# A change to a kernel

A Trainium2 kernel in raw Bass. Each change is traced through the code before it is run; then its result is given, and at the end why.

## The inputs

From the reference program:

~~~python
kernel_name = 'mk_recurrent_d1_jaxref_r4_88aa77'
~~~

The reference program's inputs, by name, type and shape:

~~~text
L0_attn_x_bld: float32 [4, 1024, 256]
L0_attn_Wq: float32 [256, 16, 64]
L0_attn_Wkv_down: float32 [256, 64]
L0_attn_Wk_up: float32 [64, 16, 64]
L0_attn_Wv_up: float32 [64, 16, 64]
L0_attn_Wout: float32 [16, 64, 256]
L0_ffn_wqkv: float32 [2, 256, 1536]
L0_ffn_q_scale: float32 [2, 64]
L0_ffn_k_scale: float32 [2, 64]
L0_ffn_wo: float32 [2, 512, 256]
L0_ffn_ln_g: float32 [2, 256]
L0_ffn_ln_b: float32 [2, 256]
L0_ffn_w1: float32 [2, 256, 1364]
L0_ffn_b1: float32 [2, 1364]
L0_ffn_w2: float32 [2, 682, 256]
L0_ffn_b2: float32 [2, 256]
~~~

## The kernel

This version passes the check below. Parts that the changes do not touch are left out, as marked.

~~~python
from contextlib import ExitStack
import itertools
import numpy as np
import concourse.bass as bass
from concourse import mybir
F32 = mybir.dt.float32
F32R = mybir.dt.float32r
ALU = mybir.AluOpType
ACT = mybir.ActivationFunctionType
AX_X = mybir.AxisListType.X
AX_XY = mybir.AxisListType.XY
P = 128
B, N, D = 4, 1024, 256
KD = D // P
NT = N // P
# ... lines 16 to 20 left out
TZ = 2
# ... lines 22 to 24 left out
DH = 64
LH = 8
LP = LH // 2
INNER = LH * DH
DEPTH = 2
# ... lines 30 to 33 left out
GH = 16
GP = GH // 2
# ... lines 36 to 39 left out
SQ = 32
def rows_of(j):
    return HW if j < HT - 1 else HREM
def rotary_tables():
# ... lines 44 to 50 left out
    scale = np.power(base[None, :], power[:, None]).astype(f)
# ... lines 52 to 54 left out
def semaphores(nc, ctx, prefix, names):
    return {n: ctx.enter_context(nc.semaphore(prefix + n)) for n in names.split()}
def clear(nc, sems):
    with nc.Block() as block:
        @block.gpsimd
        def _(pool):
            for sem in sems.values():
                pool.sem_clear(sem)
def forget(pool, sems):
    for sem in sems.values():
# ... lines 65 to 84 left out
def stage_front(nc, x, A, G, xnorm, turns, kept, ident, eps, small, wqkv, ps):
    (wqkv_d, q_scale, k_scale, wo, ln_g, ln_b, w1, b1, w2, b2, rot) = A
# ... lines 87 to 91 left out
    with ExitStack() as ctx:
        sb = lambda n, sh, dt=F32: ctx.enter_context(nc.sbuf_tensor(n, sh, dt))
        s = semaphores(nc, ctx, "f_", "x_in0 x_in1 x_in2 x_in3 stats moments dev rstd xn xnT copied load rot_in w_in0 w_in1 w_in2 w_in3 "
                       "whi wlo zero masked scaled tab tq tk turned g g_out o o_out g_in turns0 turns1 xn_out0 "
                       "xn_out1 xn_out2 xn_out3 gq go")
        late = "tab copied load g_out o_out whi wlo turns0 turns1 gq go xn_out0 xn_out1 xn_out2 xn_out3".split()
        over, last = ({n: sem for n, sem in s.items() if (n in late) == some} for some in (False, True))
# ... lines 99 to 117 left out
        NB = KD * NC
        with nc.Block() as block:
            @block.sync
            def _(sp):
                def tokens(b):
                    sp.dma_start(xtok[:, b, :, :], x[b].rearrange("(t p) d -> p t d", p=P)).then_inc(s[f"x_in{b}"], 16)
# ... lines 124 to 171 left out
            def _(dve):
                def moments(b):
                    dve.wait_ge(s[f"x_in{b}"], 16)
                    for t in range(NT):
                        dve.bn_stats(bst[:, b, t, :], xtok[:, b, t, :]).then_inc(s["stats"], 1)
                    for t in range(NT):
                        dve.wait_ge(s["stats"], NT * b + t + 1)
                        dve.bn_aggr(mv[:, b, t, :], bst[:, b, t, :]).then_inc(s["moments"], 1)
                def norms(b):
# ... lines 181 to 183 left out
                    for t in range(NT):
                        dve.tensor_scalar(xtok[:, b, t, :], xtok[:, b, t, :], mv[:, b, t, 0:1], rstd[:, b, t:t + 1],
                                          ALU.subtract, ALU.mult).then_inc(s["xn"], 1)
# ... lines 187 to 196 left out
                dve.tensor_scalar(qsc[:, :, 0, :], qsc[:, :, 0, :], 8.0, None, ALU.mult).then_inc(s["scaled"], 1)
# ... lines 198 to 208 left out
            def _(pool):
                pool.memset(mask[:, :], 0.0).then_inc(s["zero"], 1)
                pool.wait_ge(s["scaled"], 1)
# ... lines 212 to 229 left out
            def _(pe):
                def tokens(b):
                    for kt in range(KD):
                        for c in range(NC):
                            if b:
                                pe.wait_ge(s["copied"], NB * (b - 1) + kt * NC + c + 1)
                            for t in range(TC):
                                g = c * TC + t
                                pe.wait_ge(s["xn"], NT * b + g + 1)
# ... lines 239 to 281 left out
            def _(act):
                def deviations(b):
                    act.wait_ge(s["moments"], NT * (b + 1))
# ... lines 285 to 299 left out
                def queries():
                    for k in range(KD):
                        for a in range(2):
                            i = 2 * k + a
                            act.wait_ge(s["g"], i + 1)
                            act.activation(gq_s[:, k, :].rearrange("p (j a n) -> p j a n", j=GP, a=2)[:, :, a, :],
                                           ps[:, 4 + i, :].rearrange("p (j n) -> p j n", j=GP), ACT.Copy,
                                           scale=DH ** -0.5).then_inc(s["g_out"], 1)
# ... lines 308 to 325 left out
class Flow:
    PIECES, FIRST = 12, 4
    TILES = ("load", "split", "proj", "norm", "val", "turn", "scores", "share", "scale", "blocks", "move", "weigh", "divide")
# ... lines 329 to 359 left out
        at = self.DUE[engine][kind]
# ... lines 361 to 365 left out
    def events(self, engine):
        found = []
        for kind, at in self.DUE[engine].items():
            if kind == "bring":
                some = [(kind, n) for n in range(self.FIRST, DEPTH * self.PIECES)]
            else:
                some = [(kind, n) for n in range(self.T if kind in self.TILES else self.Q)]
                if isinstance(at, tuple):
                    some = [e + (i,) for e in some for i in range(len(at))]
# ... lines 375 to 378 left out
        self.bank, self.before = {}, {}
# ... lines 380 to 394 left out
def layers(nc, hold, ahead, A, small, wqkv_parts, turns, xnorm, mid, state, ident, ones, eps, ps):
    (wqkv, q_scale, k_scale, wo, ln_g, ln_b, w1, b1, w2, b2, rot) = A
    b1c, b2c, lg, lb, mask = (small[n] for n in ("b1", "b2", "lg", "lb", "mask"))
    flow = Flow()
    T, Q, PIECES, FIRST = flow.T, flow.Q, flow.PIECES, flow.FIRST
    H2, NV, NA, NP, HALF = DH // 2, 5, 3, 2, 3 * INNER // 2
    NB, MOVED = P // SQ, 16 * (P // SQ) ** 2
    with ExitStack() as ctx:
# ... lines 403 to 421 left out
        mx = sb("l_mx", [P, 2, 2, 4])
        sm = sb("l_sm", [P, 2, 2, 4])
        rl = sb("l_rl", [P, 2, 2, 4])
        PP = sb("l_pp", [P, NP, 4, 2 * P])
        BT = sb("l_bt", [P, NB, 2, 4, 2, SQ])
        PT = sb("l_pt", [P, 2, NB, 2, 4, 2, SQ])
# ... lines 428 to 452 left out
        heads = lambda ap: ap.rearrange("p k (h d) -> p k h d", h=LH)
# ... lines 454 to 486 left out
        with nc.Block() as block:
            @block.sync
            def _(sp):
                def load(g):
# ... lines 491 to 495 left out
                    if l:
                        sp.wait_ge(s["out"], 16 * ((g - B * NT) // TC + 1))
                    first = 1 if t == 0 else 0
                    sp.dma_start(xt[:, g % 2, 0, :], src[:, 0, t * P:(t + 1) * P]).then_inc(s[f"x_in{g % 2}"], 16)
                    sp.dma_start(xt[:, g % 2, 1, first:P], src[:, 1, t * P - 1 + first:(t + 1) * P - 1]
                                 ).then_inc(s[f"x_in{g % 2}"], 16)
# ... lines 502 to 521 left out
                def move(g):
                    sp.wait_ge(s["blocks"], 2 * (g + 1))
                    if g >= 2:
                        sp.wait_ge(s["pv"], g - 1)
                    for i in range(NB):
                        for j in range(NB):
                            sp.dma_start(PT[j * SQ:(j + 1) * SQ, g % 2, i, :, :, :, :],
                                         BT[i * SQ:(i + 1) * SQ, j, :, :, :, :]).then_inc(s[f"pt{g % 2}"], 16)
                def store(q):
# ... lines 531 to 554 left out
            def _(pe):
# ... lines 556 to 578 left out
                def scores(g, h, bank):
# ... lines 580 to 592 left out
                    last.then_inc(s["sc"], 1)
                def weigh(g, bank):
# ... lines 595 to 606 left out
                    last.then_inc(s["pv"], 1)
                def project(q, bank):
                    pe.wait_ge(s["clo"], TC * (q + 1))
                    if q % (B * NC) == 0:
                        pe.wait_ge(s["wlo"], cut(PIECES * (q // (B * NC)) + 5))
                    for m in range(KD):
                        f = slice(m * P, (m + 1) * P)
                        three(pe, ps[:, bank + m, :], [(Wo_hi[:, k, f], Wo_lo[:, k, f], ch[:, k, :], cl[:, k, :])
                                                       for k in range(LP)]).then_inc(s["wo"], 1)
# ... lines 616 to 681 left out
            def _(act):
                act.preload_act_table_set("natural_log_exp_and_others")
                def split(g):
                    act.wait_ge(s[f"x_in{g % 2}"], 32 * (g // 2 + 1))
                    act.wait_ge(s["xz"], g // NT + 1)
                    if g >= 2:
                        act.wait_ge(s["vp"], g - 1)
                        act.wait_ge(s["qk"], g - 1)
                    act.activation(xh[:, g % 2, :, :], xt[:, g % 2, :, :], ACT.Copy).then_inc(s["xhi"], 1)
# ... lines 691 to 695 left out
                def norms(g):
# ... lines 697 to 701 left out
                    act.activation(rn0[:, g % 2, :], lnq[:, g % 2, :], ACT.Exp, scale=-0.5).then_inc(s["rn0"], 1)
                def val(g, bank):
                    act.wait_ge(s["vp"], g + 1)
                    if g >= NV:
                        act.wait_ge(s["pv"], g - NV + 2)
                    act.activation(vv[:, g % NV, :], ps[:, bank, :], ACT.Copy).then_inc(s["v"], 1)
                def turn(g, bank):
                    act.wait_ge(s["turn"], g + 1)
                    if g >= 2:
                        act.wait_ge(s["sc"], 2 * (g - 1))
                    act.activation(Kh[:, both(g), :, :].rearrange("p i j n -> p i (j n)"), ps[:, bank:bank + 2, :],
                                   ACT.Copy).then_inc(s["qkhi"], 1)
                def exps(g, h, bank):
                    i, n = 2 * g + h, width(g)
                    if i >= NP:
                        act.wait_ge(s["blocks"], i - NP + 1)
                    if g >= 2:
                        act.wait_ge(s["rl"], i - 3)
                    for a in range(2):
                        for jj in range(2):
                            at = 2 * a + jj
                            act.wait_ge(s["mx"], 4 * i + 2 * a + 2)
                            act.activation(PP[:, i % NP, at, 0:n], ps[:, bank + a, jj * 2 * P:jj * 2 * P + n], ACT.Exp,
                                           bias=mx[:, g % 2, h, at:at + 1], scale=-1.0, accum_out=sm[:, g % 2, h, at:at + 1]
                                           ).then_inc(s["ex"], 1)
                def divide(g, bank):
                    act.wait_ge(s["pv"], g + 1)
                    if g // TC:
                        act.wait_ge(s["wo"], KD * (g // TC))
                    act.activation(ch[:, :, g % TC * P:(g % TC + 1) * P], ps[:, bank, :].rearrange("p (j q) -> p j q", j=LP),
                                   ACT.Copy).then_inc(s["chi"], 1)
# ... lines 733 to 737 left out
                def deviate(q, bank):
# ... lines 739 to 745 left out
                    act.activation(vr[:, :], vl[:, :], ACT.Exp, scale=-0.5).then_inc(s["vr"], 1)
# ... lines 747 to 762 left out
                def gate(q, j):
# ... lines 764 to 794 left out
            def _(dve):
                def bring(n):
                    l, p = n // PIECES, n % PIECES
                    dve.wait_ge(s[f"w_in{n % 2}"], landed(n))
                    if l:
                        sem, value = (("vp", B * NT) if p < 4 else ("wo", KD * B * NC) if p < 6 else
                                      ("upa", HT * B * NC) if p < 10 else ("dn", HT * B * NC))
                        dve.wait_ge(s[sem], value)
                        if p < 4:
                            dve.wait_ge(s["qk"], B * NT)
# ... lines 805 to 833 left out
                def largest(g, h, bank):
# ... lines 835 to 839 left out
                    dve.wait_ge(s["sc"], i + 1)
                    if g >= 2:
                        dve.wait_ge(s["ex"], 4 * (i - 3))
                    for a in range(2):
                        for jj in range(2):
                            at = 2 * a + jj
                            block_ = ps[:, bank + a, jj * 2 * P:jj * 2 * P + n]
                            dve.tensor_tensor_reduce(block_, block_, mk, -1.0, BIG, ALU.add, ALU.min,
                                                     mx[:, g % 2, h, at:at + 1]).then_inc(s["mx"], 1)
                def share(g, h):
                    i = 2 * g + h
                    dve.wait_ge(s["ex"], 4 * (i + 1))
                    if g >= 2:
                        dve.wait_ge(s["scaled"], i - 3)
                    dve.reciprocal(rl[:, g % 2, h, :], sm[:, g % 2, h, :]).then_inc(s["rl"], 1)
                def blocks(g, h):
                    i, n = 2 * g + h, width(g)
                    dve.wait_ge(s["scaled"], i + 1)
# ... lines 858 to 861 left out
                    dve.transpose(BT[:, :, h, :, 0:n // P, :].rearrange("p j a r q -> p a r j q"),
                                  PP[:, i % NP, :, 0:n].rearrange("p a (r j q) -> p a r j q", j=NB, q=SQ)
                                  ).then_inc(s["blocks"], 1)
                def divide(g, bank):
                    dve.wait_ge(s["chi"], g + 1)
                    cols = slice(g % TC * P, (g % TC + 1) * P)
                    dve.tensor_tensor(cl[:, :, cols], ps[:, bank, :].rearrange("p (j q) -> p j q", j=LP), ch[:, :, cols],
                                      ALU.subtract).then_inc(s["clo"], 1)
                def residual(q, bank):
                    dve.wait_ge(s["xw_in"], 16 * (q + 1))
                    for k in range(KD):
                        dve.wait_ge(s["wo"], KD * q + k + 1)
# ... lines 874 to 940 left out
            def _(pool):
                def split(g):
                    pool.wait_ge(s["xhi"], g + 1)
                    pool.tensor_tensor(xl[:, g % 2, :, :], xt[:, g % 2, :, :], xh[:, g % 2, :, :], ALU.subtract
                                       ).then_inc(s["xlo"], 1)
                    if g + 2 < T and leads(g + 2):
                        pool.wait_ge(s["xlo"], g + 1)
                        pool.memset(xt[:, g % 2, 1, 0:1], 0.0).then_inc(s["xz"], 1)
# ... lines 949 to 965 left out
                def scale(g, h):
                    i, n = 2 * g + h, width(g)
                    pool.wait_ge(s["rl"], i + 1)
                    view = PP[:, i % NP, :, 0:n]
                    pool.tensor_tensor(view, view, rl[:, g % 2, h, :].unsqueeze(2).to_broadcast([P, 4, n]), ALU.mult
                                       ).then_inc(s["scaled"], 1)
# ... lines 972 to 980 left out
                def gate(q, j):
# ... lines 982 to 986 left out
                pool.memset(BT[:, :, :, :, :, :], 0.0).then_inc(s["blank"], 1)
                for e in flow.program["pool"]:
                    if e[0] == "split":
                        split(e[1])
                    elif e[0] == "norm":
                        norms(e[1])
                    elif e[0] == "scale":
                        scale(e[1], e[2])
                    elif e[0] == "var":
                        deviate(e[1])
                    elif e[0] == "gate":
                        gate(e[1], e[2])
    return s
def stage_g(nc, s, over, first_in, room, x, kept, xnorm, state, out, ident, ps):
    with ExitStack() as ctx:
        sb = lambda n, sh, dt=F32: ctx.enter_context(nc.sbuf_tensor(n, sh, dt))
        two = lambda n, sh: (sb(n + "_hi", sh, F32R), sb(n + "_lo", sh, F32R))
        room(ctx)
        weights = two("g_wq", [P, KD, GH * DH]) + two("g_wo", [P, GP, D]) + two("g_wk", [P, KD, 2 * DH])
        consts = (sb("g_eye", [P, 2, P], F32R), sb("g_cut", [P, 2, P], F32R))
        attend_g(nc, s, over, first_in, x, xnorm, state, out, ident, ps, weights, consts)
# ... lines 1008 to 1023 stand in the diff
    def __init__(self):
        self.units = [(b, t, r) for b in range(B) for c in range(NZ) for r in range(4 if c * TZ >= self.LONG else 2)
                      for t in range(c * TZ, (c + 1) * TZ)]
        self.pairs, self.first, self.start, now = [], [], [], 0.0
        self.chunk, self.used, self.heads = [None] * (Z + 1), {}, [0]
        for u, (b, t, r) in enumerate(self.units):
            z = (b * NT + t) // TZ
            if self.chunk[z] is None:
                self.chunk[z] = len(self.pairs)
            self.first.append(len(self.pairs))
            for p in range(self.count(u)):
# ... lines 1035 to 1037 left out
                self.heads.append(self.heads[-1] + self.wide(t))
                now += self.COST[t]
        self.first.append(len(self.pairs))
# ... lines 1041 to 1043 left out
        for k, (u, p) in enumerate(self.pairs):
            if self.units[u][1] in (4, 5):
                self.thirds[k] = len(self.thirds) + 1
        self.unit_of = [self.pairs[k][0] for k in self.chunk[:Z]] + [len(self.units)]
        K, U = len(self.pairs), len(self.units)
        heads = [(k, a) for k in range(K) for a in range(self.heads[k + 1] - self.heads[k])]
        apart = [(k, a) for k, a in heads if a == 0 or self.apart(k)]
        some = [(k, a) for k, a in heads if a == 0 or self.long(k)]
        events = {"scores": [e for k in range(K) for e in self.steps(k)], "share": [("share", k) for k in range(K)],
                  "exp": [("exp", k, a) for k, a in heads], "scale": [("scale", k) for k in range(K)],
                  "largest": [("largest", k, a) for k, a in apart], "blocks": [("blocks", k, a) for k, a in some],
                  "weigh": [("weigh", u, i) for u in range(U) for i in range(2 if self.units[u][1] else 1)],
                  "query": [("query", z, i) for z in range(Z) for i in range(GP // 2)],
                  "wout": [("wout", z, m) for z in range(Z) for m in range(KD)],
# ... lines 1058 to 1083 left out
    def rank(self, engine, event):
        kind, n = event[:2]
        at = self.RANK[engine][kind]
        if kind in ("scores", "share", "exp", "scale", "largest", "blocks"):
            return self.start[n] + at
        if kind in ("weigh", "evacuate", "divide", "move"):
            return self.start[self.first[n + 1] - 1] + at
        if kind in ("split_x", "latent", "values"):
            return self.start[self.chunk[n]] + at
        if kind == "query":
            return self.start[self.chunk[n]] + event[2] * (self.start[self.chunk[n + 1]] - self.start[self.chunk[n]]) / 4 + at
        if kind in ("xn", "f") or (kind == "gate" and engine == "act"):
            return self.start[self.chunk[2 * n]] + at
        return self.start[self.chunk[n + 1]] + at
    def cost(self, engine, event):
        kind, n = event[:2]
        if kind in ("scores", "share", "exp", "scale", "largest", "blocks"):
            t = self.units[self.pairs[n][0]][1]
            w, heads = (t + 1) * P, self.wide(t)
            if kind == "scores":
                parts = [256] * 3 if t in (4, 5) else [min(w - c, CH) for c in range(0, w, CH)]
                if len(event) > 2:
                    return 0.15 + 3 * (w / 2 / 2400 + 0.018) + 0.09 * event[2]
                return 0.1 + heads / 2 * (0.18 + sum(3 * (c / 2400 + (0.018 if c > P else 0.056)) for c in parts))
            return {"share": 0.12, "exp": 0.235 + 0.00084 * w, "scale": 0.06 + 0.00183 * w * heads}.get(
                kind, 0.08 + 0.00104 * w * (1 if (self.apart(n) if kind == "largest" else self.long(n)) else heads))
        if kind == "weigh":
            t = self.units[n][1]
            some = 1 if t == 0 else (t + 2) // 2 if event[2] == 0 else t + 1 - (t + 2) // 2
            return 0.1 + some * (0.44 if t >= self.LONG else 0.91)
# ... lines 1114 to 1121 stand in the diff
                ("pool", "split_x"): 1.25}.get((engine, kind), 0.6)
    LANDING = {"xn": 4.5, "f": 4.5, "x": 3.5, "store": 3.0, "move": 2.5}
    def needs(self, engine, event):
        kind, n = event[:2]
        out = []
        if kind in ("scores", "share", "exp", "scale", "largest", "blocks"):
            u, p = self.pairs[n]
            b, t, r = self.units[u]
            z = (b * NT + t) // TZ
            lead = u >= 2 and p == 0
            last = self.first[u - 1] - 1 if lead else None
            tail = lambda kind, k: (kind, k, 1 if self.long(k) else 0)
            end = lambda k: ("exp", k, self.wide(self.units[self.pairs[k][0]][1]) - 1)
            if kind == "scores" and len(event) > 2 and event[2]:
                out += [("pe", ("scores", n, 0))]
            elif kind == "scores":
                out += [("dve", ("query",) + divmod(self.query_of(u, p), GP // 2)), ("dve", ("latent", z))]
            elif kind == "largest":
# ... lines 1140 to 1142 left out
            elif kind == "exp":
                out += [("dve", ("largest", n, event[2] if self.apart(n) else 0))]
                if lead and event[2] == 0:
                    out += [("dve", tail("blocks", last)), ("dve", ("share", last))]
            elif kind == "share":
                out += [("act", end(n))] + ([("pool", ("scale", last))] if lead else [])
            elif kind == "scale":
                out += [("dve", ("share", n))]
# ... lines 1151 to 1164 stand in the diff
        elif kind == "evacuate":
            out += [("pe", ("weigh", n, 1 if self.units[n][1] else 0))] + ([("pool", ("divide", n - 2))] if n >= 2 else [])
        elif kind == "divide":
            b, t, r = self.units[n]
            z = (b * NT + t) // TZ
            out += [("act", ("evacuate", n))] + ([("pe", ("wout", z - 1, KD - 1))] if z else [])
        elif kind == "split_x":
            if engine == "pool":
                out += [("act", event)]
            else:
                out += [("sp", ("xn", n // 2))] if n >= 2 else []
                out += [("pe", ("latent", n - 1)), ("pe", ("query", n - 1, GP // 2 - 1))] if n else []
        elif kind == "latent":
            out += [("pool", ("split_x", n))] if engine == "pe" else [("pe", event)] if engine == "act" else [("act", event)]
            if engine in ("pe", "act") and n >= 2 * NZ and n % NZ == 0:
                out += [("pe", self.steps(self.chunk[n - NZ] - 1)[-1])]
        elif kind == "values":
            out += [("act", ("latent", n))] if engine == "pe" else [("pe", event)]
            if engine in ("pe", "act") and n >= 2 * NZ and n % NZ == 0:
                v = self.unit_of[n - NZ] - 1
                out += [("pe", ("weigh", v, 1))]
        elif kind == "query":
            out += [("pool", ("split_x", n))] if engine == "pe" else [("pe", event)] if engine == "act" else [("act", event)]
# ... lines 1188 to 1209 left out
        self.bank, self.before = {}, {}
        done, waiting, clock, at = {}, {}, {engine: 0.0 for engine in self.queues}, {}
        for engine, queues in self.queues.items():
# ... lines 1213 to 1268 left out
    def room(self, event, free, now):
        late = lambda some: max(now, *(free[i] for i in some)) if all(free[i] is not None for i in some) else None
        if event[0] != "scores":
            some = [i for i in range(8) if free[i] is not None]
# ... lines 1273 to 1293 left out
    def claim(self, event, banks, free, holder, until):
# ... lines 1295 to 1298 left out
        self.before[event] = list(dict.fromkeys(holder[i] for i in banks if holder[i]))
        self.bank[event] = banks if kind == "scores" else banks[0]
        for i, bank in enumerate(banks):
            if kind == "scores":
                heads = self.heads[n + 1] - self.heads[n]
                reader = ("act", ("exp", n, i if self.apart(n) else heads - 1))
            else:
                engine, name = self.READERS[kind]
                reader = (engine, (name, n) + (event[2:] if kind == "query" else ()))
            free[bank], holder[bank] = None, reader[1] if kind == "scores" else event
            until.setdefault(reader, []).append(bank)
def attend_g(nc, s, over, first_in, x, xnorm, state, out, ident, ps, weights, consts):
    Gh, Gl, Oh, Ol, Kh, Kl = weights
    eye, cut = consts
    plan = Plan()
    units, pairs, first = plan.units, plan.pairs, plan.first
    U, K, WIDE = len(units), len(pairs), 8 * CH
    CZ, NCU = TZ * P, 2
    with ExitStack() as ctx:
# ... lines 1318 to 1321 left out
        latV = sb("g_latV", [P, 2, NT, DH])
        qh, ql = two("g_q", [P, QS, 2, CZ])
        fT = sb("g_fT", [P, KD, CH])
        xtok = sb("g_xtok", [P, TZ, D])
        mx = sb("g_mx", [P, 2, 8])
        sm = sb("g_sm", [P, 2, 8])
        rl = sb("g_rl", [P, 2, 8])
        even = sb("g_pp", [P, WIDE])
        BT = sb("g_bt", [P, 2, 4, WIDE // 4])
        PT = sb("g_turned", [P, 2, 4, WIDE // 4])
        ctxu = sb("g_ctxu", [P, NCU, CH])
# ... lines 1333 to 1339 stand in the diff
        PP = (even[:, :], odd[:, :, :, :].rearrange("p n a c -> p (n a c)"))
        def keys(u):
            return (units[u][1] + 1) * P
        def probs(k, a, n=1):
            at = mine(k, a)
            return PP[pairs[k][0] % 2][:, at * keys(pairs[k][0]):(at + n) * keys(pairs[k][0])]
        def mine(k, a=0):
            u, p = pairs[k]
# ... lines 1348 to 1355 stand in the diff
            b, t, r = units[u]
            return (b * NT + t) // TZ, slice(t % TZ * P, (t % TZ + 1) * P)
        def scored(k, a):
            banks, n = plan.bank["scores", k], keys(pairs[k][0])
            if plan.long(k):
                at = banks[0] * CH + a * n
            else:
                at = banks[a % 2] * CH + a // 2 * n
# ... lines 1364 to 1367 left out
        def parts(k, a):
            at, n, out = scored(k, a)[1], keys(pairs[k][0]), [0]
            while out[-1] < n:
                step = CH - (at + out[-1]) % CH
                out.append(min(n, out[-1] + min(step, CH // 2 if len(plan.bank["scores", k]) == 3 else step)))
            return list(zip(out, out[1:]))
        done = {"latent": lambda z: ("latlo", z + 1), "values": lambda z: ("v", z + 1),
                "query": lambda z, i: ("qlo", GP // 2 * z + i + 1), "exp": lambda k, a: ("ex", heads[k] + a + 1),
                "weigh": lambda u, i: ("ev", u + 1), "wout": lambda z, m: ("prod", z + 1), "back": lambda z: ("y", z + 1)}
        with nc.Block() as block:
            @block.sync
            def _(sp):
                def load_xn(c):
                    sp.wait_ge(s["vt"], 2 * c)
                    sp.dma_start(xn[:, :, :], xnorm[c // NC, :, :, c % NC * CH:(c % NC + 1) * CH]).then_inc(s["xn_in"], 16)
                def load_gate(c):
                    if c:
                        sp.wait_ge(s["back"], 2 * c)
                    sp.dma_start(fT[:, :, :], state[c // NC, :, :, c % NC * CH:(c % NC + 1) * CH]).then_inc(s["f_in"], 16)
                def rows(z):
                    return slice(z * CZ % N, z * CZ % N + CZ)
                def load_x(z):
                    if z:
                        sp.wait_ge(s["out"], 16 * z)
                    sp.dma_start(xtok[:, :, :], x[z * CZ // N, rows(z)].rearrange("(t p) d -> p t d", p=P)
                                 ).then_inc(s["x_in"], 16)
                def move(u):
                    sp.wait_ge(s["blocks"], heads[first[u + 1]])
                    if u >= 2:
# ... lines 1397 to 1403 stand in the diff
                    sp.wait_ge(s["y"], z + 1)
                    sp.dma_start(out[z * CZ // N, rows(z)].rearrange("(t p) d -> p t d", p=P), xtok[:, :, :]
                                 ).then_inc(s["out"], 16)
                for e in plan.program["sp"]:
                    if e[0] == "xn":
                        load_xn(e[1])
                    elif e[0] == "f":
# ... lines 1411 to 1413 left out
                    elif e[0] == "move":
                        move(e[1])
                    elif e[0] == "store":
                        store(e[1])
                sp.wait_ge(s["out"], 16 * Z)
            @block.tensor
            def _(pe):
                def latent(z, bank):
                    pe.wait_ge(s["xlo"], z + 1)
                    pe.wait_ge(s["klo"], 2)
                    three(pe, ps[:, bank, 0:CZ], [(Kh[:, k, :], Kl[:, k, :], xnh[:, k, :], xnl[:, k, :])
                                                  for k in range(KD)]).then_inc(s["lat"], 1)
                def values(z, bank):
                    pe.wait_ge(s["latf"], z + 1)
                    for t in range(TZ):
                        last = pe.transpose(ps[:, bank, t * DH:(t + 1) * DH],
                                            xn[0:DH, 0, z % 2 * CZ + t * P:z % 2 * CZ + (t + 1) * P], ident[0:DH, 0:DH])
                    last.then_inc(s["vt"], 1)
                def query(z, i, bank):
# ... lines 1433 to 1441 left out
                def scores(k, banks):
# ... lines 1443 to 1448 left out
                    pe.wait_ge(s["qlo"], at + 1)
                    pe.wait_ge(s["latlo"], z + 1)
                    for jj in range(plan.wide(t) // 2):
                        j = jj if plan.wide(t) == 4 else p % 2
                        for m, own in enumerate(zip(parts(k, 2 * jj), parts(k, 2 * jj + 1))):
                            if len(banks) == 3 and m == 2:
                                pe.wait_ge(s["middle"], plan.thirds[k])
# ... lines 1456 to 1461 left out
                            if len(banks) == 3 and m == 5 - t:
                                last.then_inc(s["middle"], 1)
# ... lines 1464 to 1468 left out
                    last.then_inc(s["sc"], 1)
                def half(k, i):
                    u, p = pairs[k]
                    b, t, r = units[u]
                    z, tok = tile(u)
                    at, n = plan.query_of(u, p), keys(u)
                    if i == 0:
                        pe.wait_ge(s["qlo"], at + 1)
                        pe.wait_ge(s["latlo"], z + 1)
# ... lines 1478 to 1489 left out
                                last = pe.matmul(ps[:, banks[a], n // 2 - P + 64 * m:n // 2], eye[rows, m, :],
                                                 cut[rows, m, 64 * m:P], start=False, stop=(m == 1), skip_group_check=True)
                    if i == 1:
                        last.then_inc(s["sc"], 1)
                def weigh(u, i, bank):
                    b, t, r = units[u]
                    some = range(t + 1) if t == 0 else range((t + 2) // 2) if i == 0 else range((t + 2) // 2, t + 1)
# ... lines 1497 to 1502 stand in the diff
                        for a in range(2):
                            o = ps[64 * a:64 * a + 64, bank, 0:plan.size(u) // 2 * P].rearrange("p (h i q) -> p h i q", i=4, q=32)
                            last = pe.matmul(o, latV[:, b % 2, c, :], turned[:, :, a, c, :, :], start=(c == 0), stop=(c == t),
                                             skip_group_check=True)
                    if some[-1] == t:
                        last.then_inc(s["pv"], 1)
                def wout(z, m, bank):
                    pe.wait_ge(s["clo"], plan.unit_of[z + 1])
# ... lines 1511 to 1513 left out
                    three(pe, ps[:, bank, m * CZ:(m + 1) * CZ], [(Oh[:, j, f], Ol[:, j, f], ch[:, j, :], cl[:, j, :])
                                                                 for j in range(GP)]).then_inc(s["wo"], 1)
                def back(z, bank):
                    pe.wait_ge(s["prod"], z + 1)
                    for t in range(TZ):
# ... lines 1519 to 1521 left out
                    last.then_inc(s["back"], 1)
                for e in plan.program["pe"]:
# ... lines 1524 to 1526 left out
                    if e[0] == "latent":
                        latent(e[1], plan.bank[e])
# ... lines 1529 to 1543 left out
            def _(act):
# ... lines 1545 to 1551 left out
                def gate(c):
                    act.wait_ge(s["f_in"], 16 * (c + 1))
                    act.activation(fT[:, :, :], fT[:, :, :], ACT.Silu).then_inc(s["silu"], 1)
                    act.preload_act_table_set("natural_log_exp_and_others")
                def split_x(z):
                    act.wait_ge(s["xn_in"], 16 * (z // 2 + 1))
                    if z:
                        act.wait_ge(s["lat"], z)
                        act.wait_ge(s["q"], GP // 2 * z)
                    act.activation(xnh[:, :, :], xn[:, :, z % 2 * CZ:(z % 2 + 1) * CZ], ACT.Copy).then_inc(s["xhi"], 1)
                def latent(z, bank):
                    cols = slice(z * CZ % N, z * CZ % N + CZ)
                    act.wait_ge(s["lat"], z + 1)
                    if z >= 2 * NZ and z % NZ == 0:
                        act.wait_ge(s["sc"], plan.chunk[z - NZ])
                    act.activation(lath[:, z // NZ % 2, cols], ps[:, bank, 0:CZ], ACT.Copy).then_inc(s["lathi"], 1)
                    act.wait_ge(s["xlo"], z + 1)
                    act.activation(xn[0:DH, 0, z % 2 * CZ:(z % 2 + 1) * CZ], ps[0:DH, bank, 0:CZ], ACT.Copy
                                   ).then_inc(s["latf"], 1)
                def values(z, bank):
                    act.wait_ge(s["vt"], z + 1)
                    if z >= 2 * NZ and z % NZ == 0:
                        act.wait_ge(s["pv"], plan.unit_of[z - NZ])
# ... lines 1575 to 1577 left out
                def query(z, i, bank):
                    act.wait_ge(s["q"], GP // 2 * z + i + 1)
                    n = GP // 2 * z + i
                    if n >= QS:
                        act.wait_ge(s["sc"], plan.used[n - QS] + 1)
                    act.activation(qh[:, n % QS, :, :], ps[:, bank, :].rearrange("p (j n) -> p j n", j=2), ACT.Copy
                                   ).then_inc(s["qhi"], 1)
                def exps(k, a):
                    u, p = pairs[k]
                    act.wait_ge(s["mx"], heads[k] + a + 1)
# ... lines 1588 to 1590 left out
                    if u >= 2 and p == 0 and a == 0:
                        act.wait_ge(s["blocks"], heads[first[u - 1]])
                        act.wait_ge(s["rl"], first[u - 1])
                    at = mine(k, a)
                    to = probs(k, a).rearrange("p (i c) -> p i c", i=2) if plan.apart(k) else probs(k, a)
                    act.activation(to, both(k, a) if plan.apart(k) else scored(k, a)[0], ACT.Exp, bias=mx[:, u % 2, at:at + 1],
                                   accum_out=sm[:, u % 2, at:at + 1]).then_inc(s["ex"], 1)
                def move(u):
                    act.wait_ge(s["blocks"], heads[first[u + 1]])
                    if u >= 2:
                        act.wait_ge(s["pv"], u - 1)
                    for i in range(4):
                        for j in range(4):
                            if (i, j) in plan.ASIDE[units[u][1]]:
                                act.dma_start(PT[32 * j:32 * j + 32, u % 2, i, 0:run(u)],
                                              BT[32 * i:32 * i + 32, u % 2, j, 0:run(u)]).then_inc(s[f"own{u % 2}"], 16)
                def evacuate(u, bank):
                    act.wait_ge(s["pv"], u + 1)
                    if u >= NCU:
                        act.wait_ge(s["clo"], u - NCU + 1)
# ... lines 1611 to 1613 left out
                    act.activation(ctxu[:, u % NCU, 0:n], ps[:, bank, 0:n], ACT.Copy).then_inc(s["ev"], 1)
# ... lines 1615 to 1634 left out
            def _(dve):
# ... lines 1636 to 1662 left out
                def latent(z, bank):
                    cols = slice(z * CZ % N, z * CZ % N + CZ)
                    dve.wait_ge(s["latf"], z + 1)
                    dve.tensor_tensor(latl[:, z // NZ % 2, cols], ps[:, bank, 0:CZ], lath[:, z // NZ % 2, cols], ALU.subtract
                                      ).then_inc(s["latlo"], 1)
                def query(z, i, bank):
                    dve.wait_ge(s["qhi"], GP // 2 * z + i + 1)
                    n = (GP // 2 * z + i) % QS
                    dve.tensor_tensor(ql[:, n, :, :], ps[:, bank, :].rearrange("p (j n) -> p j n", j=2), qh[:, n, :, :], ALU.subtract).then_inc(s["qlo"], 1)
                def largest(k, a):
                    u, p = pairs[k]
                    dve.wait_ge(s["sc"], k + 1)
                    if u >= 2 and p == 0 and a == 0:
                        dve.wait_ge(s["ex"], heads[first[u - 1]])
                    if plan.apart(k):
                        at = mine(k, a)
                        dve.tensor_reduce(mx[:, u % 2, at:at + 1], both(k, a), AX_XY, ALU.max, negate=True
                                          ).then_inc(s["mx"], 1)
                    elif plan.long(k):
                        at, n = mine(k), keys(u)
                        pair = flat[:, scored(k, 0)[1]:scored(k, 0)[1] + 2 * n].rearrange("p (a n) -> p a n", a=2)
                        dve.tensor_reduce(mx[:, u % 2, at:at + 2], pair, AX_X, ALU.max, negate=True).then_inc(s["mx"], 2)
                    else:
                        n, at = plan.wide(units[u][1]), plan.bank["scores", k][0]
                        some = ps[:, at:at + 2, 0:n // 2 * keys(u)].rearrange("p a (j n) -> p a j n", n=keys(u))
                        to = mx[:, u % 2, mine(k):mine(k) + n].rearrange("p (j a) -> p a j", a=2)
                        dve.tensor_reduce(to, some, AX_X, ALU.max, negate=True).then_inc(s["mx"], n)
                def share(k):
                    u, p = pairs[k]
                    dve.wait_ge(s["ex"], heads[k + 1])
                    if u >= 2 and p == 0:
                        dve.wait_ge(s["scaled"], first[u - 1])
                    own = slice(mine(k), mine(k) + plan.wide(units[u][1]))
                    dve.reciprocal(rl[:, u % 2, own], sm[:, u % 2, own]).then_inc(s["rl"], 1)
                def blocks(k, a):
                    u, p = pairs[k]
                    n = 1 if plan.long(k) else plan.wide(units[u][1])
                    dve.wait_ge(s["scaled"], k + 1)
# ... lines 1701 to 1706 stand in the diff
                                  probs(k, a, n).rearrange("p (h r j q) -> p h r j q", r=R, j=4, q=32)).then_inc(s["blocks"], n)
                def gate(z, bank):
                    dve.wait_ge(s["silu"], z // 2 + 1)
                    dve.wait_ge(s["wo"], KD * (z + 1))
                    cols = slice(z % 2 * CZ, (z % 2 + 1) * CZ)
                    dve.tensor_tensor(fT[:, :, cols], ps[:, bank, :].rearrange("p (m n) -> p m n", m=KD), fT[:, :, cols],
                                      ALU.mult).then_inc(s["prod"], 1)
                def residual(z, bank):
                    dve.wait_ge(s["x_in"], 16 * (z + 1))
                    dve.wait_ge(s["back"], z + 1)
                    dve.tensor_tensor(xtok[:, :, :], ps[:, bank, :].rearrange("p (t d) -> p t d", t=TZ), xtok[:, :, :], ALU.add
                                      ).then_inc(s["y"], 1)
                products()
                for e in plan.program["dve"]:
                    if e[0] == "latent":
                        latent(e[1], plan.bank[e])
                    elif e[0] == "query":
                        query(e[1], e[2], plan.bank[e])
                    elif e[0] == "largest":
                        largest(e[1], e[2])
                    elif e[0] == "share":
                        share(e[1])
                    elif e[0] == "blocks":
                        blocks(e[1], e[2])
                    elif e[0] == "gate":
                        gate(e[1], plan.bank["wout", e[1], 0])
# ... lines 1733 to 1735 left out
            def _(pool):
# ... lines 1737 to 1741 left out
                def split_x(z):
                    pool.wait_ge(s["xhi"], z + 1)
                    pool.tensor_tensor(xnl[:, :, :], xn[:, :, z % 2 * CZ:(z % 2 + 1) * CZ], xnh[:, :, :], ALU.subtract
                                       ).then_inc(s["xlo"], 1)
                def scale(k):
                    u, p = pairs[k]
                    pool.wait_ge(s["rl"], k + 1)
                    n = plan.wide(units[u][1])
                    view = probs(k, 0, n).rearrange("p (a n) -> p a n", a=n)
                    pool.tensor_tensor(view, view, rl[:, u % 2, mine(k):mine(k) + n].unsqueeze(2).to_broadcast([P, n, keys(u)]),
                                       ALU.mult).then_inc(s["scaled"], 1)
                def divide(u):
                    z, tok = tile(u)
                    n = plan.size(u) // 2
                    j = slice(units[u][2] * n, (units[u][2] + 1) * n)
                    view = ctxu[:, u % NCU, 0:n * P].rearrange("p (j q) -> p j q", j=n)
                    pool.wait_ge(s["ev"], u + 1)
                    if z:
                        pool.wait_ge(s["wo"], KD * z)
# ... lines 1761 to 1766 stand in the diff
                    elif e == ("divide", 2):
                        divide(e[1])
                        forget(pool, over)
                    elif e[0] == "scale":
# ... lines 1771 to 1776 stand in the diff
def build(nc, x, Wq, Wkv_down, Wk_up, Wv_up, Wout, wqkv, q_scale, k_scale, wo, ln_g, ln_b, w1, b1, w2, b2,
          rot, out):
    dram = lambda n, sh: nc.dram_tensor(n, sh, F32).ap()
    xnorm, mid, state = (dram(n, [B, P, KD, N]) for n in ("xnorm", "mid", "state"))
    turns = dram("turns", [DEPTH, NT, P, 4 * DH])
    kept = dram("g_queries", [P, KD, GH * DH]), dram("g_outputs", [P, GP, D])
    with ExitStack() as ctx:
# ... lines 1784 to 1791 left out
        room = lambda some: some.enter_context(nc.sbuf_tensor("g_early", [P, 8 * CH + KD * CH + KD * DH], F32))
        staged = probs[:, :, :, :].rearrange("p n a c -> p (n a c)")
        gq_s = staged[:, 0:2 * GH * DH].rearrange("p (k n) -> p k n", k=KD)
        go_s = staged[:, 2 * GH * DH:4 * GH * DH].rearrange("p (j n) -> p j n", j=GP)
        with ExitStack() as layer:
            sb = lambda n, sh, dt=F32: layer.enter_context(nc.sbuf_tensor(n, sh, dt))
            parts = sb("l_wqkv_hi", [P, KD, 3 * INNER], F32R), sb("l_wqkv_lo", [P, KD, 3 * INNER], F32R)
            small = dict(b1=sb("l_b1", [P, DEPTH, 2, HT]), b2=sb("l_b2", [P, DEPTH, KD]), lg=sb("l_lg", [P, DEPTH, KD]),
                         lb=sb("l_lb", [P, DEPTH, KD]), mask=sb("l_mask", [P, 3 * P]))
# ... lines 1801 to 1807 stand in the diff
                     (gq_s, kept[0], gs["gq_in"]), (go_s, kept[1], gs["go_in"]))
            ls = layers(nc, ctx, ahead, A, small, parts, turns, xnorm, mid, state, ident, ones, eps, ps)
        stage_g(nc, gs, ls, (down, tokens, probs, gq_s, go_s), room, x, kept, xnorm, state, out, ident, ps)
_INS = ["L0_attn_x_bld", "L0_attn_Wq", "L0_attn_Wkv_down", "L0_attn_Wk_up", "L0_attn_Wv_up", "L0_attn_Wout",
        "L0_ffn_wqkv", "L0_ffn_q_scale", "L0_ffn_k_scale", "L0_ffn_wo", "L0_ffn_ln_g", "L0_ffn_ln_b",
        "L0_ffn_w1", "L0_ffn_b1", "L0_ffn_w2", "L0_ffn_b2"]
def kernel(**inputs):
    import numpy as _np
# ... lines 1816 to 1831 left out
~~~

## The check

Each version is built for the chip and then run in the instruction-level simulator with its race detector on. The run must end, and the outputs must be finite and agree with the reference within bounds. A version can fail by a data race, a semaphore race, a deadlock, NaN or inf, wrong values, a read of memory that it has not written, or a refusal by the build. The simulator fills memory that was never written with NaN and refuses most reads of bytes that still belong to an earlier tile. The race detector takes semaphore waits and drains, with what follows from them, as order. Queue order serves between TensorE's matmuls and transposes, except in the row-tile case below; on another engine it does not order a compute instruction's write after an earlier compute instruction's read, whatever the distance. It also counts as data races, when nothing orders them, two engines on one PSUM bank and 32-partition quadrant, reads included; two matmuls from different row tiles of one tiling mode into one bank and quadrant; and two Pool instructions in which different Q7 cores both read or both write the same 16 partitions, the cores being counted from each operand's start partition. A wait on an engine's compute instruction covers its earlier compute instructions. Most reads of SBUF or PSUM bytes last written under another tensor's name are refused, padding included.

## Change 1, to the kernel above

~~~diff
--- before.py
+++ after.py
@@ -1008,16 +1008,17 @@
 class Plan:
     LONG = NT // 2
     ASIDE = (((0, 0), (1, 1), (2, 2), (3, 3)),) * LONG + (((0, 0), (1, 1)),) * (NT - LONG)
-    COST = (3.471, 3.519, 2.419, 3.062, 4.333, 5.048, 2.885, 5.766)
+    BELOW = ((),) * LONG + (((2, 2), (3, 3)),) * (NT - LONG)
+    COST = (5.066, 3.78, 2.794, 2.559, 4.043, 4.94, 3.575, 3.892)
     RANK = {
-        "pe": {"latent": -47.88, "values": -29.05, "query": -34.61, "scores": -24.34, "weigh": 9.15, "wout": 44.86,
+        "pe": {"latent": -46.93, "values": -45.64, "query": 2.83, "scores": -24.15, "weigh": 9.8, "wout": 40.75,
               "back": 30.91},
-        "act": {"split_x": -31.25, "latent": -45.22, "values": -28.31, "query": -23.3, "exp": -3.37,
-              "evacuate": 4.64, "gate": 1.21, "move": 0.23},
-        "dve": {"latent": -16.34, "query": -43.2, "largest": 9.59, "share": -14.23, "blocks": 21.4, "gate": 24.02,
-              "back": 1.84},
-        "pool": {"split_x": -30.64, "scale": -27.92, "divide": 13.5},
-        "sp": {"xn": -28.83, "f": 20.74, "x": 17.94, "move": -3.85, "store": 40.5},
+        "act": {"split_x": -29.86, "latent": -97.04, "values": -30.71, "query": -15.42, "exp": -0.79, "evacuate": 5.37,
+              "gate": 16.42, "move": 39.05},
+        "dve": {"latent": -43.32, "query": -18.71, "largest": 9.59, "share": -12.07, "blocks": 21.46, "gate": -41.78,
+              "back": -51.92},
+        "pool": {"split_x": -32.9, "scale": -8.81, "divide": 18.37, "move": -1.14},
+        "sp": {"xn": 13.3, "f": -27.73, "x": 55.61, "move": -13.19, "store": 61.01},
     }
     READERS = {"latent": ("dve", "latent"), "values": ("act", "values"), "query": ("dve", "query"),
                "weigh": ("act", "evacuate"), "wout": ("dve", "gate"), "back": ("dve", "back")}
@@ -1114,8 +1115,8 @@
         if kind in ("evacuate", "divide"):
             return (0.0009 if engine == "act" else 0.0035) * self.size(n) * P / 2 + 0.1
         if kind == "move":
-            aside = len(self.ASIDE[self.units[n][1]])
-            return 0.6 * (aside if engine == "act" else 16 - aside)
+            aside, below = len(self.ASIDE[self.units[n][1]]), len(self.BELOW[self.units[n][1]])
+            return {"act": 0.635 * aside, "pool": 1.0 * below, "sp": 0.635 * (16 - aside - below)}[engine]
         return {("pe", "latent"): 0.8, ("pe", "values"): 0.3, ("pe", "query"): 1.5, ("pe", "wout"): 2.85, ("pe", "back"): 0.5,
                 ("act", "split_x"): 0.5, ("act", "latent"): 0.8, ("act", "values"): 0.2, ("act", "query"): 0.5,
                 ("act", "gate"): 3.6, ("dve", "latent"): 0.4, ("dve", "query"): 0.6, ("dve", "gate"): 0.65, ("dve", "back"): 0.65,
@@ -1151,14 +1152,14 @@
             else:
                 out += [("pool", ("scale", n))]
                 if lead and event[2] == 0:
-                    out += [("sp", ("move", u - 2)), ("act", ("move", u - 2))]
+                    out += [(some, ("move", u - 2)) for some in ("sp", "act", "pool")]
         elif kind == "move":
             k = self.first[n + 1] - 1
             out += [("dve", ("blocks", k, 1 if self.long(k) else 0))]
             out += [("pe", ("weigh", n - 2, 1 if self.units[n - 2][1] else 0))] if n >= 2 else []
         elif kind == "weigh":
             b, t, r = self.units[n]
-            out += [("sp", ("move", n)), ("act", ("move", n)), ("act", ("values", (b * NT + t) // TZ))]
+            out += [(some, ("move", n)) for some in ("sp", "act", "pool")] + [ ("act", ("values", (b * NT + t) // TZ))]
             ago = self.units[max(n - 2, 0)]
             z = (ago[0] * NT + ago[1]) // TZ
             out += [("pe", ("wout", z - 1, KD - 1))] if z else []
@@ -1333,7 +1334,7 @@
         ch, cl = two("g_ctx", [P, GP, CZ])
         kd, xn, odd, gq_s, go_s = first_in
         tri = ctxu[:, 0, :].rearrange("p (k n) -> p k n", k=4)
-        late = "x_in f_in silu clo latlo v qlo ex ev wo prod back y out".split()
+        late = "x_in f_in silu clo latlo v qlo ex ev wo prod back y out sub0 sub1".split()
         past, last = ({n: sem for n, sem in s.items() if (n in late) == some} for some in (False, True))
         flat = ps[:, :, :].rearrange("p c n -> p (c n)")
         heads = plan.heads
@@ -1348,8 +1349,10 @@
             return p * plan.wide(units[u][1]) + a
         def kept(u):
             return sum(len(plan.ASIDE[units[v][1]]) for v in range(u % 2, u + 1, 2))
+        def below(u):
+            return sum(len(plan.BELOW[units[v][1]]) for v in range(u % 2, u + 1, 2))
         def moved(u):
-            return 16 * (u // 2 + 1) - kept(u)
+            return 16 * (u // 2 + 1) - kept(u) - below(u)
         def run(u):
             return plan.size(u) * keys(u) // 4
         def tile(u):
@@ -1397,7 +1400,7 @@
                         sp.wait_ge(s["pv"], u - 1)
                     for i in range(4):
                         for j in range(4):
-                            if (i, j) not in plan.ASIDE[units[u][1]]:
+                            if (i, j) not in plan.ASIDE[units[u][1]] + plan.BELOW[units[u][1]]:
                                 sp.dma_start(PT[32 * j:32 * j + 32, u % 2, i, 0:run(u)],
                                              BT[32 * i:32 * i + 32, u % 2, j, 0:run(u)]).then_inc(s[f"pt{u % 2}"], 16)
                 def store(z):
@@ -1497,6 +1500,8 @@
                     if i == 0:
                         pe.wait_ge(s[f"pt{u % 2}"], 16 * moved(u))
                         pe.wait_ge(s[f"own{u % 2}"], 16 * kept(u))
+                        if below(u):
+                            pe.wait_ge(s[f"sub{u % 2}"], 16 * below(u))
                         pe.wait_ge(s["v"], tile(u)[0] + 1)
                     turned = PT[:, u % 2, :, 0:run(u)].rearrange("p i (h a r q) -> p h a r i q", a=2, r=t + 1, q=32)
                     for c in some:
@@ -1701,6 +1706,8 @@
                     if u >= 2 and p == 0 and a == 0:
                         dve.wait_ge(s[f"pt{u % 2}"], 16 * moved(u - 2))
                         dve.wait_ge(s[f"own{u % 2}"], 16 * kept(u - 2))
+                        if below(u - 2):
+                            dve.wait_ge(s[f"sub{u % 2}"], 16 * below(u - 2))
                     R = units[u][1] + 1
                     to = BT[:, u % 2, :, 0:run(u)].rearrange("p j (h r q) -> p h r j q", r=R, q=32)
                     dve.transpose(to[:, mine(k, a):mine(k, a) + n],
@@ -1761,6 +1768,15 @@
                     pool.tensor_copy(ch[:, j, tok], view).then_inc(s["chi"], 1)
                     pool.wait_ge(s["chi"], u + 1)
                     pool.tensor_tensor(cl[:, j, tok], view, ch[:, j, tok], ALU.subtract).then_inc(s["clo"], 1)
+                def move(u):
+                    pool.wait_ge(s["blocks"], heads[first[u + 1]])
+                    if u >= 2:
+                        pool.wait_ge(s["pv"], u - 1)
+                    for i in range(4):
+                        for j in range(4):
+                            if (i, j) in plan.BELOW[units[u][1]]:
+                                pool.dma_start(PT[32 * j:32 * j + 32, u % 2, i, 0:run(u)],
+                                               BT[32 * i:32 * i + 32, u % 2, j, 0:run(u)]).then_inc(s[f"sub{u % 2}"], 16)
                 for e in plan.program["pool"]:
                     if e[0] == "split_x":
                         split_x(e[1])
@@ -1771,6 +1787,8 @@
                         scale(e[1])
                     elif e[0] == "divide":
                         divide(e[1])
+                    elif e[0] == "move" and plan.BELOW[units[e[1]][1]]:
+                        move(e[1])
                 pool.wait_ge(s["clo"], len(units))
                 forget(pool, past)
         clear(nc, last)
@@ -1801,7 +1819,7 @@
             A = (wqkv, q_scale, k_scale, wo, ln_g, ln_b, w1, b1, w2, b2, rot)
             stage_front(nc, x, A, (Wq, Wkv_down, Wk_up, Wv_up, Wout), xnorm, turns, kept, ident, eps, small, parts, ps)
             gs = semaphores(nc, ctx, "g_", "kd_in gq_in go_in khi klo ghi glo ohi olo zero tri eye cut silu xn_in x_in f_in xhi xlo "
-                                    "lat lathi latf latlo vt v q qhi qlo sc middle mx ex rl scaled blocks pt0 pt1 own0 own1 pv ev chi clo wo "
+                                    "lat lathi latf latlo vt v q qhi qlo sc middle mx ex rl scaled blocks pt0 pt1 own0 own1 sub0 sub1 pv ev chi clo wo "
                                     "prod back y out")
             ahead = ((down[:, :, :], Wkv_down.rearrange("(k p) c -> p k c", p=P), gs["kd_in"]),
                      (tokens[:, :, :], xnorm[0, :, :, 0:CH], gs["xn_in"]),
~~~

### Trace

1. The hunks in order.
- `Plan`: new `BELOW`, empty for t<4 and ((2,2),(3,3)) for t≥4. New `COST` and `RANK` numbers, and a new `"move"` kind on pool. These touch engine order and bank choice.
- `cost`: move is priced per engine.
- `needs`: `blocks` and `weigh` also depend on `("pool", ("move", …))`.
- `late`: gains `sub0 sub1`.
- `below(u)` is added, and `moved(u)` now subtracts it.
- SP `move` skips the BELOW pairs.
- PE `weigh` and DVE `blocks` wait on `sub{u % 2}`.
- Pool gains `move(u)`, DMAs from BT to PT that increment `sub`, and a dispatch branch.
- `semaphores`: `sub0 sub1` are created.

2. Are all 16 block pairs of each unit moved exactly once? For t<4, ASIDE holds four diagonal pairs, BELOW none, and SP moves 12. For t≥4, ACT moves (0,0),(1,1), Pool moves (2,2),(3,3), and SP moves the 12 off-diagonal ones. `plan.ASIDE[...] + plan.BELOW[...]` concatenates two tuples of pairs, so the membership test is right. PT loses no block and none is written twice.

3. Do the counts match? `NZ` chunks of TZ=2 tiles give the unit order of one batch: t=0 and t=1 with r 0..1, as u=0..3; t=2,3 as u=4..7; then t=4,5 with r 0..3, as u=8..15; then t=6,7 as u=16..23 (within a chunk r is the outer loop).
- u=0: kept 4, below 0, moved 16-4=12. SP issued 12.
- u=8: parity 0 holds u=0,2,4,6,8. Kept is 4·4+2=18, below is 2, moved is 16·5-20=60. SP issued 5·12=60.
- u=23: parity 1 holds 12 units, four short and eight long. Kept is 16+16=32, below is 16, moved is 192-48=144=12·12.
- u=24, the next batch's first short unit: below stays 16 from u=22, the wait is for 256, and it has already been met.
- Last unit, u=95: 48 units of its parity, 32 of them long, so below is 64 and the wait is 1024, which is every increment `sub1` receives.

No wait asks for more than is issued.

4. Can increments of two units meet one wait on `sub`? The Trainium skill's DMA page warns that two DMAs in flight on one semaphore can pass a partial count. Here the PE waits for the cumulative full count, two DMAs of the same unit included. Unit u+2 shares the semaphore, and Pool's `move(u+2)` first executes `pool.wait_ge(s["pv"], u + 1)`. `pv` reaches u+1 only after `weigh(u)`, which itself waited `16 * below(u)`. So no increment of u+2 can be in flight while the PE waits for u. DVE's wait for u-2 in `blocks` of u precedes that unit's `blocks` increments, on which `move(u)` waits. This closes by `pv` and by `blocks`.

5. Are the BT accesses ordered?
- Pool's read: `pool.wait_ge(s["blocks"], heads[first[u + 1]])` covers all transposes of unit u, because the increments total `heads`.
- DVE's rewrite of the slot for u+2: its first transpose waits `pt`, `own` and now `sub` for u. If `below(u)` is zero, Pool has issued nothing into that parity yet, so skipping the wait loses nothing.

Later transposes of u+2 follow that wait on the same engine. BT closes.

6. Are the PT accesses ordered? Pool writes partitions 64..95 at i=2 and 96..127 at i=3. SP and ACT write other (j,i) cells. Rows are 0:run(u); for t=7 with four heads, run is 4·1024/4=1024 of the slot's WIDE/4=1024 columns, so the access is in bounds. The earlier reader of the slot is `weigh(u-2)`, and `pv` ≥ u-1 says it is done. `weigh(u)` waits on the three semaphores at `i == 0`; for long t the second half `i=1` follows on the PE. Every byte has a writer under the name PT before the read.

7. Is a Pool DMA legal here? BT and PT are default F32 SBUF tensors, so there is no cast, no PSUM and no transpose. Each DMA moves 32 partitions of one contiguous row, at most 4 KiB each, with partitions in dim 0 on both sides. The descriptor load is small, and the increment is 16. It closes.

8. Could the in-order Pool queue deadlock? A Pool move blocks later `scale` and `divide`. `move(u)` waits for `blocks`, which wait `scaled` for unit u, work that Pool itself performs. `needs("move")` names the last `blocks` of the unit and `weigh(n-2)`, exactly the two waits. The planner places the move after these are done in its own clock, so `scale` of that unit is already earlier in Pool's program. `scale` of u+1 behind the move needs nothing from the move that runs backward. The new `weigh` and `blocks` needs match the new waits. Empty moves stay in the plan but emit nothing, which only removes waits.

9. Does `needs` on `("pool", ("move", n))` name an event that exists? The queues are built in lines left out; `RANK["pool"]` now has `move`, and `e[0] == "move" and plan.BELOW[...]` expects events for every unit. Whether the builder draws queues from RANK is not visible, and the printed lines hold nothing against it. `rank` covers `move` for any engine and `cost` returns a value for "pool".

10. Does the new order break a hand-written wait? Each kind is still issued in index order per engine by the printed counts. Checked against `needs`: `evacuate` waits clo ≥ u-1, matched by `divide(n-2)`; `divide` waits `wo`, matched by `wout(z-1)`; ACT `latent` for a reused half waits `sc` ≥ chunk, matched by the last step of the pair before; `exps` waits `blocks` and `rl`, matched by the lead terms. PSUM banks change, but `claim` records the old holder in `before` and `done` gives its last reader's semaphore: `latlo` for latent, `qlo` for query, `ex` for scores, `ev` for weigh. The order is by semaphore, not by estimated time.

11. Are the clears ordered? `pt`, `own`, `blocks` and `pv` are in `past`, cleared by Pool after `clo` ≥ len(units). Every move has landed by then, since the last `weigh`s waited on them, and the DVE waits come before those units' blocks. Pool's own waits on `blocks` and `pv` precede in its queue. `sub0` and `sub1` are in `late`, cleared in `clear(nc, last)` after the block; their last increments are covered by PE's last waits. The early `forget(pool, over)` after `("divide", 2)` keeps its branch, and u=0..2 issue no Pool DMA.

12. Is there room? No SBUF or PSUM tensor is added. The `g_` list goes from 46 to 48 names. The skill gives 256 semaphores on the core, of which some are reserved; the whole total cannot be formed from the printed lines, and two more are a small step.

13. The riskiest new access is Pool's DMA reading BT while DVE wants the slot back; `dve.wait_ge(s[f"sub{u % 2}"], 16 * below(u - 2))` closes it. What remains is the unseen scheduler under new ranks, where the printed needs agree with the waits. The forecast is a pass.

Verdict before the run: it passes the check (chance of passing: 85 in 100).

### Result

The version passed the check. It also gave the right result on a Trainium2 chip.

## Why change 1 passed

A near version failed with a semaphore race:

~~~text
SemaphoreRace: Pool (I-34007) drains, which waits for semaphore $179  to reach 1024, the software DGE's count for the DMAs it queued on it, but the semaphore is at 0 after being decremented or cleared by Pool (I-33990) without a dma_reset: on hardware Pool is still waiting (dma_reset the semaphore before clearing it).
~~~

From that version to this one:

~~~diff
--- before.py
+++ after.py
@@ -1010,14 +1010,14 @@
     ASIDE = (((0, 0), (1, 1), (2, 2), (3, 3)),) * LONG + (((0, 0), (1, 1)),) * (NT - LONG)
     BELOW = ((),) * LONG + (((2, 2), (3, 3)),) * (NT - LONG)
-    COST = (3.471, 3.519, 2.419, 3.062, 4.333, 5.048, 2.885, 5.766)
+    COST = (5.066, 3.78, 2.794, 2.559, 4.043, 4.94, 3.575, 3.892)
     RANK = {
-        "pe": {"latent": -47.88, "values": -29.05, "query": -34.61, "scores": -24.34, "weigh": 9.15, "wout": 44.86,
+        "pe": {"latent": -46.93, "values": -45.64, "query": 2.83, "scores": -24.15, "weigh": 9.8, "wout": 40.75,
               "back": 30.91},
-        "act": {"split_x": -31.25, "latent": -45.22, "values": -28.31, "query": -23.3, "exp": -3.37,
-              "evacuate": 4.64, "gate": 1.21, "move": 0.23},
-        "dve": {"latent": -16.34, "query": -43.2, "largest": 9.59, "share": -14.23, "blocks": 21.4, "gate": 24.02,
-              "back": 1.84},
-        "pool": {"split_x": -30.64, "scale": -27.92, "divide": 13.5, "move": 0.0},
-        "sp": {"xn": -28.83, "f": 20.74, "x": 17.94, "move": -3.85, "store": 40.5},
+        "act": {"split_x": -29.86, "latent": -97.04, "values": -30.71, "query": -15.42, "exp": -0.79, "evacuate": 5.37,
+              "gate": 16.42, "move": 39.05},
+        "dve": {"latent": -43.32, "query": -18.71, "largest": 9.59, "share": -12.07, "blocks": 21.46, "gate": -41.78,
+              "back": -51.92},
+        "pool": {"split_x": -32.9, "scale": -8.81, "divide": 18.37, "move": -1.14},
+        "sp": {"xn": 13.3, "f": -27.73, "x": 55.61, "move": -13.19, "store": 61.01},
     }
     READERS = {"latent": ("dve", "latent"), "values": ("act", "values"), "query": ("dve", "query"),
@@ -1335,5 +1335,5 @@
         kd, xn, odd, gq_s, go_s = first_in
         tri = ctxu[:, 0, :].rearrange("p (k n) -> p k n", k=4)
-        late = "x_in f_in silu clo latlo v qlo ex ev wo prod back y out".split()
+        late = "x_in f_in silu clo latlo v qlo ex ev wo prod back y out sub0 sub1".split()
         past, last = ({n: sem for n, sem in s.items() if (n in late) == some} for some in (False, True))
         flat = ps[:, :, :].rearrange("p c n -> p (c n)")
~~~

The easiest place to break is the end of life of the new `sub0` and `sub1`. Pool now issues DMAs of its own, `pool.dma_start(...).then_inc(s[f"sub{u % 2}"], 16)`, and these are software-DGE DMAs.

Each parity has 32 long units with two such DMAs, so each semaphore ends at 64·16 = 1024. That is the count in the near version's message.

There, `late` lacked the two names, so they fell into `past`. Pool cleared them in `forget(pool, past)`, inside the block that queued the DMAs. The message puts the clear at I-33990 and a later Pool drain at I-34007, still wanting 1024 while the semaphore reads 0. The drain is likely the one that ends the block.

The rule comes from the message: a software-DGE semaphore cleared without `dma_reset`, with no Pool drain met since its DMAs were queued, leaves a later Pool drain waiting. That PE and DVE had already waited on the semaphores did not help the near version.

Here `late` ends in `out sub0 sub1`, so the names go to `last`, and `clear(nc, last)` clears them after the block, likely with that drain already met. The near version also differs in `COST` and `RANK`, but the message names the clear, not an order. This version passed in the simulator and on the chip.

The trace in hindsight. Step 11 decided it: it placed `sub0` and `sub1` in `late`, "cleared in `clear(nc, last)` after the block". Its reason, that "their last increments are covered by PE's last waits", held in the near version too, so it does not separate the two. The software DGE's drain was missed, and step 13 named the BT reuse as the riskiest access instead.

Step 12 is false: "The `g_` list goes from 46 to 48 names". The printed list has 48 names before and 50 after.

The counts in steps 3 and 4 recount correctly, 1024 included. Steps 8, 9 and 10 rested on the left-out scheduler. The pass settles for this program that the move events are scheduled and that the new order neither deadlocks nor races.

To carry over. When a change makes Pool queue its own DMAs on a new semaphore, check where that semaphore is cleared: a clear inside the same block, with no Pool drain between those DMAs and the clear and without a `dma_reset`, fails at Pool's later drain even when every consumer has already waited for the full count.
